# A change to a kernel

A Trainium2 kernel in raw Bass. Each change is traced through the code before it is run; then its result is given, and at the end why.

## The inputs

From the reference program:

~~~python
kernel_name = 'mk_gnn_resnorm_d1_gnn_r8_ef6d66'
_drawn_inputs = setup_inputs
def setup_inputs(seed: int=0):
    np.random.seed(seed)
    _w = jnp.asarray
    def _rec_inputs():
        import jax
        import jax.numpy as jnp
        _gk = jax.random.key(seed)
        x = -0.0006008 + 1.001 * jax.random.normal(jax.random.fold_in(_gk, 1), (6250, 256), jnp.float32)
        _s = jax.random.randint(jax.random.fold_in(_gk, 2), (50000,), 0, 6250, jnp.int32)
        _d = jax.random.randint(jax.random.fold_in(_gk, 3), (50000,), 0, 6250, jnp.int32)
        _loop = jnp.arange(6250, dtype=jnp.int32)
        src = jnp.concatenate([_s, _d, _loop])
        dst = jnp.concatenate([_d, _s, _loop])
        _o = jnp.argsort(dst, stable=True)
        src = src[_o]
        dst = dst[_o]
        edge_attr_64 = 0.000312547 + 1.00004 * jax.random.normal(jax.random.fold_in(_gk, 11), (106250, 64), jnp.float32)
        return (x, src, dst, edge_attr_64)
    x, src, dst, edge_attr_64 = _rec_inputs()
    def _L0_gnn_setup():
        import jax, jax.numpy as jnp
        import numpy as np
        N, E, H, DE = (1250, 31250, 256, 64)
        EPS = 1e-05
        def _lin_init(k, fan_in, shape):
            s = 1.0 / np.sqrt(fan_in)
            return jax.random.uniform(k, shape, jnp.float32, -s, s)
        key = jax.random.key(seed)
        ks = jax.random.split(key, 12)
        x = jax.random.normal(ks[0], (N, H), jnp.float32)
        edge_index = jax.random.randint(ks[1], (2, E), 0, N)
        edge_attr = jax.random.normal(ks[2], (E, DE), jnp.float32)
        d_in = H + DE
        W1 = _lin_init(ks[3], d_in, (d_in, H))
        b1 = _lin_init(ks[4], d_in, (H,))
        W2 = _lin_init(ks[5], H, (H, H))
        b2 = _lin_init(ks[6], H, (H,))
        Wg = _lin_init(ks[7], d_in, (d_in, H))
        bg = _lin_init(ks[8], d_in, (H,))
        gamma = jnp.ones((H,), jnp.float32)
        beta = jnp.zeros((H,), jnp.float32)
        return {'x': x, 'edge_index': edge_index, 'edge_attr': edge_attr, 'W1': W1, 'b1': b1, 'W2': W2, 'b2': b2, 'Wg': Wg, 'bg': bg, 'gamma': gamma, 'beta': beta}
    _L0_gnn_all = _L0_gnn_setup()
    _L0_gnn_in = {k: v for k, v in _L0_gnn_all.items() if k in ('W1', 'b1', 'W2', 'b2', 'Wg', 'bg', 'gamma', 'beta')}
    del _L0_gnn_all
    return {'x': x, 'src': src, 'dst': dst, 'edge_attr_64': edge_attr_64, 'L0_gnn_W1': _L0_gnn_in['W1'], 'L0_gnn_b1': _L0_gnn_in['b1'], 'L0_gnn_W2': _L0_gnn_in['W2'], 'L0_gnn_b2': _L0_gnn_in['b2'], 'L0_gnn_Wg': _L0_gnn_in['Wg'], 'L0_gnn_bg': _L0_gnn_in['bg'], 'L0_gnn_gamma': _L0_gnn_in['gamma'], 'L0_gnn_beta': _L0_gnn_in['beta']}
def setup_inputs(seed=0):
    import zlib
    import numpy as np
    out = dict(_drawn_inputs(seed))
    spreads = {'L0_gnn_gamma': (1.0, 0.2), 'L0_gnn_beta': (0.0, 0.1)}
    factors = {'L0_gnn_bg': 8.0}
    for name, (base, spread) in spreads.items():
        noise = np.random.default_rng([zlib.crc32(name.encode()), seed]).standard_normal(out[name].shape)
        drawn = base * np.exp(spread * noise) if base else spread * noise
        out[name] = jnp.asarray(drawn.astype(out[name].dtype))
    for name, factor in factors.items():
        out[name] = (out[name] * factor).astype(out[name].dtype)
    return out
~~~

## The kernel

This version passes the check below. Parts that the changes do not touch are left out, as marked.

~~~python
from contextlib import ExitStack
import concourse.bass as bass
from concourse import mybir
F32 = mybir.dt.float32
F32R = mybir.dt.float32r
I32 = mybir.dt.int32
ALU = mybir.AluOpType
ACT = mybir.ActivationFunctionType
AX_X = mybir.AxisListType.X
P = 128
N, H, DE, E = 6250, 256, 64, 106250
EPS = 1e-5
TPG = 8
PPG = TPG // 2
GROUPS = -(-E // (TPG * P))
TILES = GROUPS * TPG
PAIRS = GROUPS * PPG
GE = TPG * P
HALF = GE // 2
WIN = P
SUM_ROWS = -(-(N + WIN) // P) * P
NT = -(-N // P)
XC = 7
XCHUNKS = NT // XC
XN = XC * P
NR = 8
NCHUNKS = N // (P * NR)
NREST = N - NCHUNKS * P * NR
def gnn_program(nc, xT, x, src_t, dst_t, dst, eaT, w1, b1, w2, b2, wg, bg, gamma, beta, ident_d, iota_d, out):
    assert NT == XC * XCHUNKS and 0 < NREST <= P
    node_table = nc.dram_tensor("node_table", (N, 2 * H), F32).ap()
    node_sum = nc.dram_tensor("node_sum", (SUM_ROWS, H), F32).ap()
    with ExitStack() as ctx:
        def sb(name, shape, dt=F32):
            return ctx.enter_context(nc.sbuf_tensor(name, shape, dt))
        def sem(name):
            return ctx.enter_context(nc.semaphore(name))
        bank = [ctx.enter_context(nc.psum_tensor(f"bank{i}", [P, 512], F32)) for i in range(8)]
# ... lines 39 to 42 left out
        ps_misc = bank[7]
        ident = sb("ident", [P, P])
        ident_r = sb("ident_r", [P, P], F32R)
        iota_row = sb("iota_row", [P, WIN])
        iota_part = sb("iota_part", [P, 1])
        ones = sb("ones", [P, P])
        wtab_raw = sb("wtab_raw", [P, 2, 2 * H])
        wtab_hi = sb("wtab_hi", [P, 2, 2 * H], F32R)
        wtab_lo = sb("wtab_lo", [P, 2, 2 * H], F32R)
        we_raw = sb("we_raw", [P, 2 * H])
        we_hi = sb("we_hi", [P, 2 * H], F32R)
        we_lo = sb("we_lo", [P, 2 * H], F32R)
        w2_raw = sb("w2_raw", [P, 2, H])
        w2_hi = sb("w2_hi", [P, 2, H], F32R)
        w2_lo = sb("w2_lo", [P, 2, H], F32R)
        b2_b = sb("b2_b", [P, 2, H])
        bias_tab = sb("bias_tab", [P, 2 * H])
        gamma_b = sb("gamma_b", [P, H])
        beta_b = sb("beta_b", [P, H])
        eps_t = sb("eps_t", [P, 1])
        src_idx = sb("src_idx", [P, TILES], I32)
        dst_i = sb("dst_i", [P, TILES], I32)
        dst_f = sb("dst_f", [P, TILES])
        dst_rel = sb("dst_rel", [P, TILES])
        grp_i = sb("grp_i", [GROUPS, GE], I32)
        grp_f = sb("grp_f", [GROUPS, GE])
        grp_min = sb("grp_min", [GROUPS, 1])
        grp_max = sb("grp_max", [GROUPS, 1])
        grp_span = sb("grp_span", [GROUPS, 1])
        grp_diag = sb("grp_diag", [GROUPS, 2, GROUPS])
        win_base = sb("win_base", [P, GROUPS])
        win_clip = sb("win_clip", [P, GROUPS])
        sum_idx = sb("sum_idx", [P, GROUPS], I32)
        span_max = sb("span_max", [P, 1])
        span_int = sb("span_int", [P, 1], I32)
        more_passes = sb("more_passes", [P, 1], I32)
# ... lines 79 to 91 left out
        x_raw = sb("x_raw", [P, 2, 2, XN])
        x_hi = sb("x_hi", [P, 2, 2, XN], F32R)
        x_lo = sb("x_lo", [P, 2, 2, XN], F32R)
        tab_out = sb("tab_out", [P, 2, 2 * H])
        zero_rows = sb("zero_rows", [P, H])
        n_sum = sb("n_sum", [P, 2, NR, H])
        n_x = sb("n_x", [P, 2, NR, H])
        n_bn = sb("n_bn", [P, 2, NR, 6])
        n_mv = sb("n_mv", [P, 2, 2, NR, 2])
        n_sd = sb("n_sd", [P, 2, 2, NR])
        n_rs = sb("n_rs", [P, 2, 2, NR])
        n_nm = sb("n_nm", [P, 2, 2, NR])
        consts_set = sem("consts_set")
        consts_loaded = sem("consts_loaded")
        weights_loaded = sem("weights_loaded")
        indices_loaded = sem("indices_loaded")
        w_hi_done = sem("w_hi_done")
        w_lo_done = sem("w_lo_done")
        banks_primed = sem("banks_primed")
        stat_step = sem("stat_step")
        diag_ready = sem("diag_ready")
        stats_spread = sem("stats_spread")
        passes_known = sem("passes_known")
        windows_set = sem("windows_set")
        windows_moved = sem("windows_moved")
        x_loaded = [sem(f"x_loaded{i}") for i in range(2)]
        x_hi_done = sem("x_hi_done")
        x_lo_done = sem("x_lo_done")
        table_mm = sem("table_mm")
        table_biased = sem("table_biased")
        table_stored = [sem(f"table_stored{i}") for i in range(2)]
        node_sum_set = sem("node_sum_set")
# ... lines 124 to 144 left out
        pass_open = sem("pass_open")
        sct_idx_copied = sem("sct_idx_copied")
        n_loaded = [sem(f"n_loaded{i}") for i in range(2)]
        n_bn_done = sem("n_bn_done")
        n_mv_done = sem("n_mv_done")
        n_sd_done = sem("n_sd_done")
        n_rs_done = sem("n_rs_done")
        n_nm_done = sem("n_nm_done")
        n_applied = sem("n_applied")
        n_xb_done = sem("n_xb_done")
        n_scaled = sem("n_scaled")
        n_mid_done = sem("n_mid_done")
        n_stored = [sem(f"n_stored{i}") for i in range(2)]
        xT_v = xT.rearrange("(c p) n -> p c n", c=2)
        W_LOADS = 9
        C_LOADS = 9
        norm_order = [(0, 0)]
        for c in range(NCHUNKS + 1):
            norm_order += [(c + 1, 0)] * (c < NCHUNKS) + [(c, 1)]
        block = ctx.enter_context(nc.Block())
        def passes(eng):
            eng.wait_ge(passes_known, 1)
            return eng.value_load(more_passes[0:1, 0:1], min_val=0, max_val=N // WIN + 1)
        def pass_start(eng, ps):
            eng.wait_ge(pass_open, ps + 1)
        def norm_rows(c):
            first = c * P * NR
            if c < NCHUNKS:
                return P, NR, slice(first, first + P * NR)
            return NREST, 1, slice(first, N)
        @block.sync
        def _(sp):
            sp.dma_start(x_raw[:, 0], xT_v[:, :, 0:XN]).then_inc(x_loaded[0], 16)
            for c in range(2):
                sp.dma_start(wtab_raw[:, c, 0:H], w1[c * P:(c + 1) * P, :]).then_inc(weights_loaded, 16)
                sp.dma_start(wtab_raw[:, c, H:], wg[c * P:(c + 1) * P, :]).then_inc(weights_loaded, 16)
            for k in range(2):
                sp.dma_start(we_raw[k * DE:(k + 1) * DE, 0:H], w1[H:H + DE, :]).then_inc(weights_loaded, 16)
                sp.dma_start(we_raw[k * DE:(k + 1) * DE, H:], wg[H:H + DE, :]).then_inc(weights_loaded, 16)
            sp.dma_start(w2_raw[:], w2.rearrange("(c p) f -> p c f", c=2)).then_inc(weights_loaded, 16)
            sp.dma_start(x_raw[:, 1], xT_v[:, :, XN:2 * XN]).then_inc(x_loaded[1], 16)
            for t in range(NT):
                c, tt = t // XC, t % XC
                if tt == 0 and 1 <= c and c + 1 < XCHUNKS:
                    n = min(XN, N - (c + 1) * XN)
                    sp.wait_ge(x_lo_done, c)
                    sp.dma_start(x_raw[:, (c + 1) % 2, :, 0:n],
                                 xT_v[:, :, (c + 1) * XN:(c + 1) * XN + n]).then_inc(x_loaded[(c + 1) % 2], 16)
                m = min(P, N - t * P)
                sp.wait_ge(table_biased, t + 1)
                sp.dma_start(node_table[t * P:t * P + m, :], tab_out[0:m, t % 2, :]).then_inc(table_stored[t % 2], 16)
            more = passes(sp)
            with sp.Fori(0, more + 1) as ps:
                pass_start(sp, ps)
                for h in range(2):
                    sp.dma_start(ea_raw[:, h, :], eaT[0, :, h * HALF:(h + 1) * HALF]).then_inc(ea_loaded[h], 16)
                with sp.Fori(1, GROUPS) as g:
                    for h in range(2):
                        sp.wait_ge(ea_lo_done, (ps * GROUPS + g) * PPG + (2 * h + 2 - PPG))
                        sp.dma_start(ea_raw[:, h, :], eaT[bass.ds(g, 1), :, h * HALF:(h + 1) * HALF].rearrange(
                            "o d e -> (o d) e")).then_inc(ea_loaded[h], 16)
            sp.wait_ge(pass_open, more + 2)
            for c in range(NCHUNKS + 1 + 2):
                if c >= 2:
                    q, (rows, R, at) = (c - 2) % 2, norm_rows(c - 2)
                    sp.wait_ge(n_applied, norm_order.index((c - 2, 1)) + 1)
                    sp.dma_start(out[at, :].rearrange("(p r) f -> p r f", r=R), n_sum[0:rows, q, 0:R, :]).then_inc(n_stored[q], 16)
                if c <= NCHUNKS:
                    q, (rows, R, at) = c % 2, norm_rows(c)
                    if c >= 2:
                        sp.wait_ge(n_stored[q], 16 * (c // 2))
                    sp.dma_start(n_sum[0:rows, q, 0:R, :], node_sum[at, :].rearrange("(p r) f -> p r f", r=R)).then_inc(n_loaded[q], 16)
                    sp.dma_start(n_x[0:rows, q, 0:R, :], x[at, :].rearrange("(p r) f -> p r f", r=R)).then_inc(n_loaded[q], 16)
            for q in range(2):
                sp.wait_ge(n_stored[q], 16 * ((NCHUNKS + 1 + 1 - q) // 2))
        @block.scalar
        def _(act):
            rest = E - (GROUPS - 1) * GE
            act.dma_start(grp_i[0:GROUPS - 1, :], dst[0:(GROUPS - 1) * GE].rearrange("(g e) -> g e", e=GE)).then_inc(indices_loaded, 16)
            act.dma_start(grp_i[GROUPS - 1:GROUPS, 0:rest], dst[(GROUPS - 1) * GE:E][None, :]).then_inc(indices_loaded, 16)
            act.dma_start(grp_i[GROUPS - 1:GROUPS, rest:GE], dst[E - (GE - rest):E][None, :]).then_inc(indices_loaded, 16)
            act.dma_start(dst_i[:], dst_t).then_inc(indices_loaded, 16)
            act.dma_start(src_idx[:], src_t).then_inc(indices_loaded, 16)
            act.dma_start(ident[:], ident_d).then_inc(consts_loaded, 16)
            act.dma_start(iota_row[:], iota_d[None, :].to_broadcast([P, WIN])).then_inc(consts_loaded, 16)
            act.dma_start(iota_part[:], iota_d[:, None]).then_inc(consts_loaded, 16)
            act.dma_start(bias_tab[:, 0:H], b1[None, :].to_broadcast([P, H])).then_inc(consts_loaded, 16)
            act.dma_start(bias_tab[:, H:], bg[None, :].to_broadcast([P, H])).then_inc(consts_loaded, 16)
            act.dma_start(gamma_b[:], gamma[None, :].to_broadcast([P, H])).then_inc(consts_loaded, 16)
            act.dma_start(beta_b[:], beta[None, :].to_broadcast([P, H])).then_inc(consts_loaded, 16)
            for t in range(2):
                act.dma_start(b2_b[:, t, :], b2[None, :].to_broadcast([P, H])).then_inc(consts_loaded, 16)
            act.dma_start(node_sum[0:N, :], x).then_inc(node_sum_set, 16)
            act.wait_ge(consts_set, 1)
            act.dma_start(node_sum[N:N + P, :], zero_rows[:]).then_inc(node_sum_set, 16)
            act.dma_start(node_sum[N + P:SUM_ROWS, :], zero_rows[0:SUM_ROWS - N - P, :]).then_inc(node_sum_set, 16)
            act.wait_ge(weights_loaded, 16 * W_LOADS)
            nc.scalar.activation(wtab_hi[:], wtab_raw[:], ACT.Copy).then_inc(w_hi_done, 1)
            for c in range(XCHUNKS):
                n = min(XN, N - c * XN)
                act.wait_ge(x_loaded[c % 2], 16 * (c // 2 + 1))
                if c >= 2:
                    act.wait_ge(table_mm, (c - 1) * XC)
                nc.scalar.activation(x_hi[:, c % 2, :, 0:n], x_raw[:, c % 2, :, 0:n], ACT.Copy).then_inc(x_hi_done, 1)
                if c == 0:
                    nc.scalar.activation(we_hi[:], we_raw[:], ACT.Copy).then_inc(w_hi_done, 1)
                    nc.scalar.activation(w2_hi[:], w2_raw[:], ACT.Copy).then_inc(w_hi_done, 1)
            def seed_gate(gc, j):
                for t in (2 * j, 2 * j + 1):
                    act.wait_ge(gathered[t], 16 * (gc + 1))
                nc.scalar.activation(ps_g[j % 2], gat[:, 2 * j:2 * j + 2, H:], ACT.Copy).then_inc(g_seeded, 1)
            def seed_core(j):
                nc.scalar.activation(ps_c[j % 2], b2_b[:], ACT.Copy).then_inc(c_seeded, 1)
            def msg_high(k, p):
                act.wait_ge(msg_done, k + 1)
                nc.scalar.activation(m_hi[:, p], msg[:, p], ACT.Copy).then_inc(mhi_done, 1)
            def copy_sum(gc, fresh=False):
                act.wait_ge(seg_done, gc * PPG + PPG)
                if not fresh:
                    act.wait_ge(sum_added, gc * 16)
                nc.scalar.activation(win_sum[:], ps_sum, ACT.Copy).then_inc(sum_copied, 1)
# ... lines 266 to 303 left out
            def norm_apply(c, norm):
                rows, R, _ = norm_rows(c)
                q, i = c % 2, norm_order.index((c, norm))
                act.wait_ge(n_mv_done, i + 1)
                nc.scalar.activation(n_sd[0:rows, q, norm, 0:R], n_mv[0:rows, q, norm, 0:R, 1], ACT.Sqrt,
                                     bias=eps_t[0:rows, :]).then_inc(n_sd_done, 1)
                act.wait_ge(n_nm_done, i + 1)
                for r in range(R):
                    last = nc.scalar.activation(n_sum[0:rows, q, r, :], n_sum[0:rows, q, r, :], ACT.Identity,
                                                scale=n_rs[0:rows, q, norm, r:r + 1], bias=n_nm[0:rows, q, norm, r:r + 1])
                last.then_inc(n_applied, 1)
            for c, norm in norm_order:
                norm_apply(c, norm)
        @block.tensor
        def _(pe):
            pe.wait_ge(consts_set, 2)
            pe.wait_ge(diag_ready, 1)
            nc.tensor.matmul(ps_misc[:, 0:2 * GROUPS], ones[0:GROUPS, :], grp_diag[:].rearrange("g a b -> g (a b)"),
                             start=True, stop=True).then_inc(stats_spread, 1)
            pe.wait_ge(w_lo_done, 1)
            for i in (2, 3, 4, 5):
                mm = nc.tensor.matmul(bank[i][:, :], wtab_hi[:, 0, 0:P], wtab_hi[:, 1, :], start=True, stop=True)
            mm.then_inc(banks_primed, 1)
            for t in range(NT):
                c, tt = t // XC, t % XC
                m = min(P, N - t * P)
                if tt == 0:
                    pe.wait_ge(x_lo_done, c + 1)
                if t >= 2:
                    pe.wait_ge(table_biased, t - 1)
                terms = [(a, b, k) for k in range(2) for a, b in ((x_hi, wtab_hi), (x_hi, wtab_lo), (x_lo, wtab_hi))]
                for i, (a, b, k) in enumerate(terms):
# ... lines 336 to 407 left out
        def _(dve):
            nc.vector.memset(zero_rows[:], 0.0).then_inc(consts_set, 1)
            nc.vector.memset(ones[:], 1.0).then_inc(consts_set, 1)
            nc.vector.memset(eps_t[:], EPS)
            dve.wait_ge(indices_loaded, 16 * 5)
            dve.wait_ge(consts_loaded, 16 * C_LOADS)
            nc.vector.tensor_copy(ident_r[:], ident[:])
            nc.vector.tensor_copy(dst_f[:], dst_i[:])
            nc.vector.tensor_copy(grp_f[:], grp_i[:]).then_inc(stat_step, 1)
            dve.wait_ge(stat_step, 1)
            nc.vector.tensor_reduce(grp_min[:], grp_f[:], AX_X, ALU.min)
            nc.vector.tensor_reduce(grp_max[:], grp_f[:], AX_X, ALU.max).then_inc(stat_step, 1)
            dve.wait_ge(stat_step, 2)
            nc.vector.tensor_tensor(grp_span[:], grp_max[:], grp_min[:], ALU.subtract).then_inc(stat_step, 1)
            dve.wait_ge(stat_step, 3)
            nc.vector.tensor_scalar(grp_diag[:, 0, :], ident[0:GROUPS, 0:GROUPS], grp_min[:, 0:1], None, ALU.mult)
            nc.vector.tensor_scalar(grp_diag[:, 1, :], ident[0:GROUPS, 0:GROUPS], grp_span[:, 0:1], None,
                                    ALU.mult).then_inc(diag_ready, 1)
            dve.wait_ge(w_hi_done, 1)
            nc.vector.tensor_tensor(wtab_lo[:], wtab_raw[:], wtab_hi[:].bitcast(F32), ALU.subtract).then_inc(w_lo_done, 1)
            def x_low(c):
                n = min(XN, N - c * XN)
                dve.wait_ge(x_hi_done, c + 1)
                nc.vector.tensor_tensor(x_lo[:, c % 2, :, 0:n], x_raw[:, c % 2, :, 0:n],
                                        x_hi[:, c % 2, :, 0:n].bitcast(F32), ALU.subtract).then_inc(x_lo_done, 1)
            x_low(0)
            dve.wait_ge(stats_spread, 1)
            nc.vector.tensor_copy(win_base[:], ps_misc[:, 0:GROUPS]).then_inc(windows_moved, 1)
            nc.vector.tensor_reduce(span_max[:], ps_misc[:, GROUPS:2 * GROUPS], AX_X, ALU.max).then_inc(stat_step, 1)
            dve.wait_ge(stat_step, 4)
            nc.vector.tensor_copy(span_int[:], span_max[:]).then_inc(stat_step, 1)
            dve.wait_ge(stat_step, 5)
            nc.vector.tensor_scalar(more_passes[:], span_int[:], WIN.bit_length() - 1, None,
                                    ALU.arith_shift_right).then_inc(passes_known, 1)
            dve.wait_ge(w_hi_done, 3)
            nc.vector.tensor_tensor(we_lo[:], we_raw[:], we_hi[:].bitcast(F32), ALU.subtract).then_inc(w_lo_done, 1)
            nc.vector.tensor_tensor(w2_lo[:], w2_raw[:], w2_hi[:].bitcast(F32), ALU.subtract).then_inc(w_lo_done, 1)
            for t in range(NT):
                c, tt = t // XC, t % XC
                m = min(P, N - t * P)
                if tt == 0 and c == 0:
                    x_low(1)
                if tt == 1 and 1 <= c < XCHUNKS - 1:
                    x_low(c + 1)
                dve.wait_ge(table_mm, t + 1)
                if t >= 2:
                    dve.wait_ge(table_stored[t % 2], 16 * (t // 2))
                nc.vector.tensor_tensor(tab_out[0:m, t % 2, :], bank[t % 2][0:m, :], bias_tab[0:m, :],
                                        ALU.add).then_inc(table_biased, 1)
            def message(k, p):
                dve.wait_ge(core_ready, k + 1)
                dve.wait_ge(gate_done, k + 1)
                nc.vector.tensor_tensor(msg[:, p], ps_c[p], gate[:, p], ALU.mult).then_inc(msg_done, 1)
            def msg_low(k, p):
                dve.wait_ge(mhi_done, k + 1)
                nc.vector.tensor_tensor(m_lo[:, p], msg[:, p], m_hi[:, p].bitcast(F32), ALU.subtract).then_inc(mlo_done, 1)
            def ea_part(j):
                return ea_raw[:, j // 2, (j % 2) * 2 * P:(j % 2 + 1) * 2 * P]
# ... lines 466 to 516 left out
            def norm_stats(c, norm):
                rows, R, _ = norm_rows(c)
                q, i = c % 2, norm_order.index((c, norm))
                for r in range(R):
                    last = nc.vector.bn_stats(n_bn[0:rows, q, r, :], n_sum[0:rows, q, r, :])
                last.then_inc(n_bn_done, 1)
                dve.wait_ge(n_bn_done, i + 1)
                for r in range(R):
                    last = nc.vector.bn_aggr(n_mv[0:rows, q, norm, r, :], n_bn[0:rows, q, r, :])
                last.then_inc(n_mv_done, 1)
            def norm_scales(c, norm):
                rows, R, _ = norm_rows(c)
                q, i = c % 2, norm_order.index((c, norm))
                dve.wait_ge(n_sd_done, i + 1)
                nc.vector.reciprocal(n_rs[0:rows, q, norm, 0:R], n_sd[0:rows, q, norm, 0:R]).then_inc(n_rs_done, 1)
                dve.wait_ge(n_rs_done, i + 1)
                nc.vector.scalar_tensor_tensor(out=n_nm[0:rows, q, norm, 0:R], in0=n_mv[0:rows, q, norm, 0:R, 0],
                                               scalar=-1.0, in1=n_rs[0:rows, q, norm, 0:R], op0=ALU.mult,
                                               op1=ALU.mult).then_inc(n_nm_done, 1)
            def norm_middle(c):
                rows, R, _ = norm_rows(c)
                q, i = c % 2, norm_order.index((c, 0))
                v = n_sum[0:rows, q, 0:R, :]
                dve.wait_ge(n_applied, i + 1)
                nc.vector.tensor_tensor(v, v, gamma_b[0:rows, None, :].to_broadcast([rows, R, H]), ALU.mult).then_inc(n_scaled, 1)
                dve.wait_ge(n_scaled, c + 1)
                dve.wait_ge(n_xb_done, c + 1)
                nc.vector.tensor_tensor(v, v, n_x[0:rows, q, 0:R, :], ALU.add).then_inc(n_mid_done, 1)
                dve.wait_ge(n_mid_done, c + 1)
            for c, norm in norm_order:
                if norm == 0:
                    dve.wait_ge(n_loaded[c % 2], 32 * (c // 2 + 1))
                else:
                    norm_middle(c)
                norm_stats(c, norm)
                norm_scales(c, norm)
        @block.gpsimd
        def _(pool):
            def waited():
                pool.sem_inc(pool_waited, 1)
# ... lines 557 to 574 left out
            def add_sum(gc, g, fresh=False):
                if not fresh:
                    pool.wait_ge(sum_added, gc * 16)
                    waited()
                nc.gpsimd.tensor_copy(sct_idx[:], sum_idx[:, bass.ds(g, 1)]).then_inc(sct_idx_copied, 1)
                pool.wait_ge(sct_idx_copied, gc + 1)
                pool.wait_ge(sum_copied, gc + 1)
                waited()
                nc.gpsimd.indirect_dma_start(
                    node_sum, bass.IndirectOffsetOnAxis(ap=sct_idx[:, 0:1], axis=0), win_sum[:], None,
                    compute_op=ALU.add).then_inc(sum_added, 16)
# ... lines 586 to 595 left out
            pool.wait_ge(indices_loaded, 16 * 5)
            pool.wait_ge(node_sum_set, 16 * 3)
            for i in range(2):
                pool.wait_ge(table_stored[i], 16 * ((NT + 1 - i) // 2))
            pool.sem_inc(pass_open, 1)
            more = passes(pool)
            with pool.Fori(0, more + 1) as ps:
# ... lines 603 to 611 left out
                add_sum(last, GROUPS - 1)
                pool.wait_ge(sum_added, last * 16 + 16)
                pool.sem_inc(pass_open, 1)
            for c in range(NCHUNKS + 1):
                rows, R, _ = norm_rows(c)
                v = n_x[0:rows, c % 2, 0:R, :]
                pool.wait_ge(n_loaded[c % 2], 32 * (c // 2 + 1))
                nc.gpsimd.tensor_tensor(v, v, beta_b[0:rows, None, :].to_broadcast([rows, R, H]), ALU.add).then_inc(n_xb_done, 1)
def kernel(x, src, dst, edge_attr_64, L0_gnn_W1, L0_gnn_b1, L0_gnn_W2, L0_gnn_b2, L0_gnn_Wg, L0_gnn_bg,
           L0_gnn_gamma, L0_gnn_beta):
# ... lines 622 to 642 left out
    args = [nc.dram_tensor("in_" + k, a.shape, mb.dt.from_np(a.dtype), kind="ExternalInput").ap()
            for k, a in arrays.items()]
    out = nc.dram_tensor("out", (N, H), mb.dt.float32, kind="ExternalOutput").ap()
# ... lines 646 to 649 left out
~~~

## The check

Each version is built for the chip and then run in the instruction-level simulator with its race detector on. The run must end, and the outputs must be finite and agree with the reference within bounds. A version can fail by a data race, a semaphore race, a deadlock, NaN or inf, wrong values, a read of memory that it has not written, or a refusal by the build. The simulator fills memory that was never written with NaN and refuses most reads of bytes that still belong to an earlier tile.

## Change 1, to the kernel above

~~~diff
--- before.py
+++ after.py
@@ -23,7 +23,9 @@
 XC = 7
 XCHUNKS = NT // XC
 XN = XC * P
-NR = 8
+TS = 4
+NR = 4
+NS = 6
 NCHUNKS = N // (P * NR)
 NREST = N - NCHUNKS * P * NR
 def gnn_program(nc, xT, x, src_t, dst_t, dst, eaT, w1, b1, w2, b2, wg, bg, gamma, beta, ident_d, iota_d, out):
@@ -65,7 +67,6 @@
         dst_f = sb("dst_f", [P, TILES])
         dst_rel = sb("dst_rel", [P, TILES])
         grp_i = sb("grp_i", [GROUPS, GE], I32)
-        grp_f = sb("grp_f", [GROUPS, GE])
         grp_min = sb("grp_min", [GROUPS, 1])
         grp_max = sb("grp_max", [GROUPS, 1])
         grp_span = sb("grp_span", [GROUPS, 1])
@@ -92,17 +93,19 @@
         x_raw = sb("x_raw", [P, 2, 2, XN])
         x_hi = sb("x_hi", [P, 2, 2, XN], F32R)
         x_lo = sb("x_lo", [P, 2, 2, XN], F32R)
-        tab_out = sb("tab_out", [P, 2, 2 * H])
+        tab_out = sb("tab_out", [P, TS, 2 * H])
         zero_rows = sb("zero_rows", [P, H])
-        n_sum = sb("n_sum", [P, 2, NR, H])
-        n_x = sb("n_x", [P, 2, NR, H])
+        n_sum = sb("n_sum", [P, NS, NR, H])
+        n_x = sb("n_x", [P, NS, NR, H])
         n_bn = sb("n_bn", [P, 2, NR, 6])
-        n_mv = sb("n_mv", [P, 2, 2, NR, 2])
-        n_sd = sb("n_sd", [P, 2, 2, NR])
-        n_rs = sb("n_rs", [P, 2, 2, NR])
-        n_nm = sb("n_nm", [P, 2, 2, NR])
+        n_mv = sb("n_mv", [P, 2, NS, NR, 2])
+        n_sd = sb("n_sd", [P, 2, NS, NR])
+        n_rs = sb("n_rs", [P, 2, NS, NR])
+        n_nm = sb("n_nm", [P, 2, NS, NR])
         consts_set = sem("consts_set")
         consts_loaded = sem("consts_loaded")
+        bias_loaded = sem("bias_loaded")
+        wtab_loaded = sem("wtab_loaded")
         weights_loaded = sem("weights_loaded")
         indices_loaded = sem("indices_loaded")
         w_hi_done = sem("w_hi_done")
@@ -119,7 +122,7 @@
         x_lo_done = sem("x_lo_done")
         table_mm = sem("table_mm")
         table_biased = sem("table_biased")
-        table_stored = [sem(f"table_stored{i}") for i in range(2)]
+        table_stored = [sem(f"table_stored{i}") for i in range(TS)]
         node_sum_set = sem("node_sum_set")
         ea_loaded = [sem(f"ea_loaded{i}") for i in range(2)]
         ea_hi_done = sem("ea_hi_done")
@@ -144,29 +147,39 @@
         sum_added = sem("sum_added")
         pass_open = sem("pass_open")
         sct_idx_copied = sem("sct_idx_copied")
-        n_loaded = [sem(f"n_loaded{i}") for i in range(2)]
-        n_bn_done = sem("n_bn_done")
-        n_mv_done = sem("n_mv_done")
-        n_sd_done = sem("n_sd_done")
-        n_rs_done = sem("n_rs_done")
-        n_nm_done = sem("n_nm_done")
-        n_applied = sem("n_applied")
+        n_loaded = [sem(f"n_loaded{i}") for i in range(NS)]
+        n_x_loaded = [sem(f"n_x_loaded{i}") for i in range(NS)]
+        n_bn_done = [sem(f"n_bn_done{i}") for i in range(2)]
+        n_mv_done = [sem(f"n_mv_done{i}") for i in range(2)]
+        n_sd_done = [sem(f"n_sd_done{i}") for i in range(2)]
+        n_rs_done = [sem(f"n_rs_done{i}") for i in range(2)]
+        n_nm_done = [sem(f"n_nm_done{i}") for i in range(2)]
+        n_applied = [sem(f"n_applied{i}") for i in range(2)]
         n_xb_done = sem("n_xb_done")
         n_scaled = sem("n_scaled")
         n_mid_done = sem("n_mid_done")
-        n_stored = [sem(f"n_stored{i}") for i in range(2)]
+        n_stored = [sem(f"n_stored{i}") for i in range(NS)]
         xT_v = xT.rearrange("(c p) n -> p c n", c=2)
-        W_LOADS = 9
-        C_LOADS = 9
-        norm_order = [(0, 0)]
-        for c in range(NCHUNKS + 1):
-            norm_order += [(c + 1, 0)] * (c < NCHUNKS) + [(c, 1)]
+        W_LOADS = 5
+        C_LOADS = 7
+        STATS_AT = (10, 20, 24)
+        NC = NCHUNKS + 1
+        def skewed(steps):
+            for n in range(NC + max(lag for _, lag in steps)):
+                for step, lag in steps:
+                    if 0 <= n - lag < NC:
+                        step(n - lag)
         block = ctx.enter_context(nc.Block())
         def passes(eng):
             eng.wait_ge(passes_known, 1)
             return eng.value_load(more_passes[0:1, 0:1], min_val=0, max_val=N // WIN + 1)
         def pass_start(eng, ps):
             eng.wait_ge(pass_open, ps + 1)
+        def x_low(eng, nc_eng, c):
+            n = min(XN, N - c * XN)
+            eng.wait_ge(x_hi_done, c + 1)
+            nc_eng.tensor_tensor(x_lo[:, c % 2, :, 0:n], x_raw[:, c % 2, :, 0:n],
+                                 x_hi[:, c % 2, :, 0:n].bitcast(F32), ALU.subtract).then_inc(x_lo_done, 1)
         def norm_rows(c):
             first = c * P * NR
             if c < NCHUNKS:
@@ -174,15 +187,14 @@
             return NREST, 1, slice(first, N)
         @block.sync
         def _(sp):
+            sp.dma_start(wtab_raw[:, :, 0:H], w1[0:H, :].rearrange("(c p) f -> p c f", c=2)).then_inc(wtab_loaded, 16)
+            sp.dma_start(wtab_raw[:, :, H:], wg[0:H, :].rearrange("(c p) f -> p c f", c=2)).then_inc(wtab_loaded, 16)
             sp.dma_start(x_raw[:, 0], xT_v[:, :, 0:XN]).then_inc(x_loaded[0], 16)
-            for c in range(2):
-                sp.dma_start(wtab_raw[:, c, 0:H], w1[c * P:(c + 1) * P, :]).then_inc(weights_loaded, 16)
-                sp.dma_start(wtab_raw[:, c, H:], wg[c * P:(c + 1) * P, :]).then_inc(weights_loaded, 16)
+            sp.dma_start(x_raw[:, 1], xT_v[:, :, XN:2 * XN]).then_inc(x_loaded[1], 16)
             for k in range(2):
                 sp.dma_start(we_raw[k * DE:(k + 1) * DE, 0:H], w1[H:H + DE, :]).then_inc(weights_loaded, 16)
                 sp.dma_start(we_raw[k * DE:(k + 1) * DE, H:], wg[H:H + DE, :]).then_inc(weights_loaded, 16)
             sp.dma_start(w2_raw[:], w2.rearrange("(c p) f -> p c f", c=2)).then_inc(weights_loaded, 16)
-            sp.dma_start(x_raw[:, 1], xT_v[:, :, XN:2 * XN]).then_inc(x_loaded[1], 16)
             for t in range(NT):
                 c, tt = t // XC, t % XC
                 if tt == 0 and 1 <= c and c + 1 < XCHUNKS:
@@ -192,7 +204,11 @@
                                  xT_v[:, :, (c + 1) * XN:(c + 1) * XN + n]).then_inc(x_loaded[(c + 1) % 2], 16)
                 m = min(P, N - t * P)
                 sp.wait_ge(table_biased, t + 1)
-                sp.dma_start(node_table[t * P:t * P + m, :], tab_out[0:m, t % 2, :]).then_inc(table_stored[t % 2], 16)
+                sp.dma_start(node_table[t * P:t * P + m, :], tab_out[0:m, t % TS, :]).then_inc(table_stored[t % TS], 16)
+            sp.dma_start(node_sum[0:N, :], x).then_inc(node_sum_set, 16)
+            sp.wait_ge(consts_set, 1)
+            sp.dma_start(node_sum[N:N + P, :], zero_rows[:]).then_inc(node_sum_set, 16)
+            sp.dma_start(node_sum[N + P:SUM_ROWS, :], zero_rows[0:SUM_ROWS - N - P, :]).then_inc(node_sum_set, 16)
             more = passes(sp)
             with sp.Fori(0, more + 1) as ps:
                 pass_start(sp, ps)
@@ -204,21 +220,23 @@
                         sp.dma_start(ea_raw[:, h, :], eaT[bass.ds(g, 1), :, h * HALF:(h + 1) * HALF].rearrange(
                             "o d e -> (o d) e")).then_inc(ea_loaded[h], 16)
             sp.wait_ge(pass_open, more + 2)
-            for c in range(NCHUNKS + 1 + 2):
-                if c >= 2:
-                    q, (rows, R, at) = (c - 2) % 2, norm_rows(c - 2)
-                    sp.wait_ge(n_applied, norm_order.index((c - 2, 1)) + 1)
-                    sp.dma_start(out[at, :].rearrange("(p r) f -> p r f", r=R), n_sum[0:rows, q, 0:R, :]).then_inc(n_stored[q], 16)
-                if c <= NCHUNKS:
-                    q, (rows, R, at) = c % 2, norm_rows(c)
-                    if c >= 2:
-                        sp.wait_ge(n_stored[q], 16 * (c // 2))
-                    sp.dma_start(n_sum[0:rows, q, 0:R, :], node_sum[at, :].rearrange("(p r) f -> p r f", r=R)).then_inc(n_loaded[q], 16)
-                    sp.dma_start(n_x[0:rows, q, 0:R, :], x[at, :].rearrange("(p r) f -> p r f", r=R)).then_inc(n_loaded[q], 16)
-            for q in range(2):
-                sp.wait_ge(n_stored[q], 16 * ((NCHUNKS + 1 + 1 - q) // 2))
+            def load(c):
+                q, (rows, R, at) = c % NS, norm_rows(c)
+                if c >= NS:
+                    sp.wait_ge(n_stored[q], 16 * (c // NS))
+                sp.dma_start(n_sum[0:rows, q, 0:R, :], node_sum[at, :].rearrange("(p r) f -> p r f", r=R)).then_inc(n_loaded[q], 16)
+                sp.dma_start(n_x[0:rows, q, 0:R, :], x[at, :].rearrange("(p r) f -> p r f", r=R)).then_inc(n_x_loaded[q], 16)
+            def store(c):
+                q, (rows, R, at) = c % NS, norm_rows(c)
+                sp.wait_ge(n_applied[1], c + 1)
+                sp.dma_start(out[at, :].rearrange("(p r) f -> p r f", r=R), n_sum[0:rows, q, 0:R, :]).then_inc(n_stored[q], 16)
+            skewed([(store, NS - 1), (load, 0)])
+            for q in range(NS):
+                sp.wait_ge(n_stored[q], 16 * ((NC + NS - 1 - q) // NS))
         @block.scalar
         def _(act):
+            act.dma_start(bias_tab[:, 0:H], b1[None, :].to_broadcast([P, H])).then_inc(bias_loaded, 16)
+            act.dma_start(bias_tab[:, H:], bg[None, :].to_broadcast([P, H])).then_inc(bias_loaded, 16)
             rest = E - (GROUPS - 1) * GE
             act.dma_start(grp_i[0:GROUPS - 1, :], dst[0:(GROUPS - 1) * GE].rearrange("(g e) -> g e", e=GE)).then_inc(indices_loaded, 16)
             act.dma_start(grp_i[GROUPS - 1:GROUPS, 0:rest], dst[(GROUPS - 1) * GE:E][None, :]).then_inc(indices_loaded, 16)
@@ -228,17 +246,11 @@
             act.dma_start(ident[:], ident_d).then_inc(consts_loaded, 16)
             act.dma_start(iota_row[:], iota_d[None, :].to_broadcast([P, WIN])).then_inc(consts_loaded, 16)
             act.dma_start(iota_part[:], iota_d[:, None]).then_inc(consts_loaded, 16)
-            act.dma_start(bias_tab[:, 0:H], b1[None, :].to_broadcast([P, H])).then_inc(consts_loaded, 16)
-            act.dma_start(bias_tab[:, H:], bg[None, :].to_broadcast([P, H])).then_inc(consts_loaded, 16)
             act.dma_start(gamma_b[:], gamma[None, :].to_broadcast([P, H])).then_inc(consts_loaded, 16)
             act.dma_start(beta_b[:], beta[None, :].to_broadcast([P, H])).then_inc(consts_loaded, 16)
             for t in range(2):
                 act.dma_start(b2_b[:, t, :], b2[None, :].to_broadcast([P, H])).then_inc(consts_loaded, 16)
-            act.dma_start(node_sum[0:N, :], x).then_inc(node_sum_set, 16)
-            act.wait_ge(consts_set, 1)
-            act.dma_start(node_sum[N:N + P, :], zero_rows[:]).then_inc(node_sum_set, 16)
-            act.dma_start(node_sum[N + P:SUM_ROWS, :], zero_rows[0:SUM_ROWS - N - P, :]).then_inc(node_sum_set, 16)
-            act.wait_ge(weights_loaded, 16 * W_LOADS)
+            act.wait_ge(wtab_loaded, 16 * 2)
             nc.scalar.activation(wtab_hi[:], wtab_raw[:], ACT.Copy).then_inc(w_hi_done, 1)
             for c in range(XCHUNKS):
                 n = min(XN, N - c * XN)
@@ -246,7 +258,8 @@
                 if c >= 2:
                     act.wait_ge(table_mm, (c - 1) * XC)
                 nc.scalar.activation(x_hi[:, c % 2, :, 0:n], x_raw[:, c % 2, :, 0:n], ACT.Copy).then_inc(x_hi_done, 1)
-                if c == 0:
+                if c == 1:
+                    act.wait_ge(weights_loaded, 16 * W_LOADS)
                     nc.scalar.activation(we_hi[:], we_raw[:], ACT.Copy).then_inc(w_hi_done, 1)
                     nc.scalar.activation(w2_hi[:], w2_raw[:], ACT.Copy).then_inc(w_hi_done, 1)
             def seed_gate(gc, j):
@@ -301,25 +314,26 @@
                     act.wait_ge(seg_done, k - 3 + p)
                     msg_high(k - 2 + p, p)
                 copy_sum(ps * GROUPS + (GROUPS - 1))
-            def norm_apply(c, norm):
-                rows, R, _ = norm_rows(c)
-                q, i = c % 2, norm_order.index((c, norm))
-                act.wait_ge(n_mv_done, i + 1)
-                nc.scalar.activation(n_sd[0:rows, q, norm, 0:R], n_mv[0:rows, q, norm, 0:R, 1], ACT.Sqrt,
-                                     bias=eps_t[0:rows, :]).then_inc(n_sd_done, 1)
-                act.wait_ge(n_nm_done, i + 1)
-                for r in range(R):
-                    last = nc.scalar.activation(n_sum[0:rows, q, r, :], n_sum[0:rows, q, r, :], ACT.Identity,
-                                                scale=n_rs[0:rows, q, norm, r:r + 1], bias=n_nm[0:rows, q, norm, r:r + 1])
-                last.then_inc(n_applied, 1)
-            for c, norm in norm_order:
-                norm_apply(c, norm)
+            def deviation(norm):
+                def step(c):
+                    rows, R, _ = norm_rows(c)
+                    act.wait_ge(n_mv_done[norm], c + 1)
+                    nc.scalar.activation(n_sd[0:rows, norm, c % NS, 0:R], n_mv[0:rows, norm, c % NS, 0:R, 1], ACT.Sqrt,
+                                         bias=eps_t[0:rows, :]).then_inc(n_sd_done[norm], 1)
+                return step
+            def apply(norm):
+                def step(c):
+                    rows, R, _ = norm_rows(c)
+                    q = c % NS
+                    act.wait_ge(n_nm_done[norm], c + 1)
+                    for r in range(R):
+                        last = nc.scalar.activation(n_sum[0:rows, q, r, :], n_sum[0:rows, q, r, :], ACT.Identity,
+                                                    scale=n_rs[0:rows, norm, q, r:r + 1], bias=n_nm[0:rows, norm, q, r:r + 1])
+                    last.then_inc(n_applied[norm], 1)
+                return step
+            skewed([(deviation(0), 0), (deviation(1), 2), (apply(0), 0), (apply(1), 3)])
         @block.tensor
         def _(pe):
-            pe.wait_ge(consts_set, 2)
-            pe.wait_ge(diag_ready, 1)
-            nc.tensor.matmul(ps_misc[:, 0:2 * GROUPS], ones[0:GROUPS, :], grp_diag[:].rearrange("g a b -> g (a b)"),
-                             start=True, stop=True).then_inc(stats_spread, 1)
             pe.wait_ge(w_lo_done, 1)
             for i in (2, 3, 4, 5):
                 mm = nc.tensor.matmul(bank[i][:, :], wtab_hi[:, 0, 0:P], wtab_hi[:, 1, :], start=True, stop=True)
@@ -327,6 +341,11 @@
             for t in range(NT):
                 c, tt = t // XC, t % XC
                 m = min(P, N - t * P)
+                if t == STATS_AT[1]:
+                    pe.wait_ge(consts_set, 2)
+                    pe.wait_ge(diag_ready, 1)
+                    nc.tensor.matmul(ps_misc[:, 0:2 * GROUPS], ones[0:GROUPS, :],
+                                     grp_diag[:].rearrange("g a b -> g (a b)"), start=True, stop=True).then_inc(stats_spread, 1)
                 if tt == 0:
                     pe.wait_ge(x_lo_done, c + 1)
                 if t >= 2:
@@ -409,50 +428,43 @@
             nc.vector.memset(zero_rows[:], 0.0).then_inc(consts_set, 1)
             nc.vector.memset(ones[:], 1.0).then_inc(consts_set, 1)
             nc.vector.memset(eps_t[:], EPS)
-            dve.wait_ge(indices_loaded, 16 * 5)
-            dve.wait_ge(consts_loaded, 16 * C_LOADS)
-            nc.vector.tensor_copy(ident_r[:], ident[:])
-            nc.vector.tensor_copy(dst_f[:], dst_i[:])
-            nc.vector.tensor_copy(grp_f[:], grp_i[:]).then_inc(stat_step, 1)
-            dve.wait_ge(stat_step, 1)
-            nc.vector.tensor_reduce(grp_min[:], grp_f[:], AX_X, ALU.min)
-            nc.vector.tensor_reduce(grp_max[:], grp_f[:], AX_X, ALU.max).then_inc(stat_step, 1)
-            dve.wait_ge(stat_step, 2)
-            nc.vector.tensor_tensor(grp_span[:], grp_max[:], grp_min[:], ALU.subtract).then_inc(stat_step, 1)
-            dve.wait_ge(stat_step, 3)
-            nc.vector.tensor_scalar(grp_diag[:, 0, :], ident[0:GROUPS, 0:GROUPS], grp_min[:, 0:1], None, ALU.mult)
-            nc.vector.tensor_scalar(grp_diag[:, 1, :], ident[0:GROUPS, 0:GROUPS], grp_span[:, 0:1], None,
-                                    ALU.mult).then_inc(diag_ready, 1)
             dve.wait_ge(w_hi_done, 1)
             nc.vector.tensor_tensor(wtab_lo[:], wtab_raw[:], wtab_hi[:].bitcast(F32), ALU.subtract).then_inc(w_lo_done, 1)
-            def x_low(c):
-                n = min(XN, N - c * XN)
-                dve.wait_ge(x_hi_done, c + 1)
-                nc.vector.tensor_tensor(x_lo[:, c % 2, :, 0:n], x_raw[:, c % 2, :, 0:n],
-                                        x_hi[:, c % 2, :, 0:n].bitcast(F32), ALU.subtract).then_inc(x_lo_done, 1)
-            x_low(0)
-            dve.wait_ge(stats_spread, 1)
-            nc.vector.tensor_copy(win_base[:], ps_misc[:, 0:GROUPS]).then_inc(windows_moved, 1)
-            nc.vector.tensor_reduce(span_max[:], ps_misc[:, GROUPS:2 * GROUPS], AX_X, ALU.max).then_inc(stat_step, 1)
-            dve.wait_ge(stat_step, 4)
-            nc.vector.tensor_copy(span_int[:], span_max[:]).then_inc(stat_step, 1)
-            dve.wait_ge(stat_step, 5)
-            nc.vector.tensor_scalar(more_passes[:], span_int[:], WIN.bit_length() - 1, None,
-                                    ALU.arith_shift_right).then_inc(passes_known, 1)
-            dve.wait_ge(w_hi_done, 3)
-            nc.vector.tensor_tensor(we_lo[:], we_raw[:], we_hi[:].bitcast(F32), ALU.subtract).then_inc(w_lo_done, 1)
-            nc.vector.tensor_tensor(w2_lo[:], w2_raw[:], w2_hi[:].bitcast(F32), ALU.subtract).then_inc(w_lo_done, 1)
+            x_low(dve, nc.vector, 0)
+            dve.wait_ge(bias_loaded, 16 * 2)
             for t in range(NT):
-                c, tt = t // XC, t % XC
                 m = min(P, N - t * P)
-                if tt == 0 and c == 0:
-                    x_low(1)
-                if tt == 1 and 1 <= c < XCHUNKS - 1:
-                    x_low(c + 1)
+                if t == STATS_AT[0]:
+                    dve.wait_ge(indices_loaded, 16 * 5)
+                    dve.wait_ge(consts_loaded, 16 * C_LOADS)
+                    nc.vector.tensor_copy(ident_r[:], ident[:])
+                    nc.vector.tensor_copy(dst_f[:], dst_i[:])
+                    nc.vector.tensor_reduce(grp_min[:], grp_i[:], AX_X, ALU.min)
+                if t == STATS_AT[0] + 2:
+                    nc.vector.tensor_reduce(grp_max[:], grp_i[:], AX_X, ALU.max).then_inc(stat_step, 1)
+                    dve.wait_ge(stat_step, 1)
+                    nc.vector.tensor_tensor(grp_span[:], grp_max[:], grp_min[:], ALU.subtract).then_inc(stat_step, 1)
+                    dve.wait_ge(stat_step, 2)
+                    nc.vector.tensor_scalar(grp_diag[:, 0, :], ident[0:GROUPS, 0:GROUPS], grp_min[:, 0:1], None, ALU.mult)
+                    nc.vector.tensor_scalar(grp_diag[:, 1, :], ident[0:GROUPS, 0:GROUPS], grp_span[:, 0:1], None,
+                                            ALU.mult).then_inc(diag_ready, 1)
+                if t == STATS_AT[2]:
+                    dve.wait_ge(stats_spread, 1)
+                    nc.vector.tensor_copy(win_base[:], ps_misc[:, 0:GROUPS]).then_inc(windows_moved, 1)
+                    nc.vector.tensor_reduce(span_max[:], ps_misc[:, GROUPS:2 * GROUPS], AX_X, ALU.max).then_inc(stat_step, 1)
+                    dve.wait_ge(stat_step, 3)
+                    nc.vector.tensor_copy(span_int[:], span_max[:]).then_inc(stat_step, 1)
+                    dve.wait_ge(stat_step, 4)
+                    nc.vector.tensor_scalar(more_passes[:], span_int[:], WIN.bit_length() - 1, None,
+                                            ALU.arith_shift_right).then_inc(passes_known, 1)
+                if t == STATS_AT[2] + 2:
+                    dve.wait_ge(w_hi_done, 3)
+                    nc.vector.tensor_tensor(we_lo[:], we_raw[:], we_hi[:].bitcast(F32), ALU.subtract).then_inc(w_lo_done, 1)
+                    nc.vector.tensor_tensor(w2_lo[:], w2_raw[:], w2_hi[:].bitcast(F32), ALU.subtract).then_inc(w_lo_done, 1)
                 dve.wait_ge(table_mm, t + 1)
-                if t >= 2:
-                    dve.wait_ge(table_stored[t % 2], 16 * (t // 2))
-                nc.vector.tensor_tensor(tab_out[0:m, t % 2, :], bank[t % 2][0:m, :], bias_tab[0:m, :],
+                if t >= TS:
+                    dve.wait_ge(table_stored[t % TS], 16 * (t // TS))
+                nc.vector.tensor_tensor(tab_out[0:m, t % TS, :], bank[t % 2][0:m, :], bias_tab[0:m, :],
                                         ALU.add).then_inc(table_biased, 1)
             def message(k, p):
                 dve.wait_ge(core_ready, k + 1)
@@ -514,42 +526,38 @@
                 msg_low(k - 2, 0)
                 message(k - 1, 1)
                 msg_low(k - 1, 1)
-            def norm_stats(c, norm):
+            def stats(norm):
+                def step(c):
+                    rows, R, _ = norm_rows(c)
+                    q = c % NS
+                    if norm == 0:
+                        dve.wait_ge(n_loaded[q], 16 * (c // NS + 1))
+                    else:
+                        dve.wait_ge(n_mid_done, c + 1)
+                    for r in range(R):
+                        last = nc.vector.bn_stats(n_bn[0:rows, norm, r, :], n_sum[0:rows, q, r, :])
+                    last.then_inc(n_bn_done[norm], 1)
+                    dve.wait_ge(n_bn_done[norm], c + 1)
+                    for r in range(R):
+                        last = nc.vector.bn_aggr(n_mv[0:rows, norm, q, r, :], n_bn[0:rows, norm, r, :])
+                    last.then_inc(n_mv_done[norm], 1)
+                return step
+            def scales(norm):
+                def step(c):
+                    rows, R, _ = norm_rows(c)
+                    rs, nm = (v[0:rows, norm, c % NS, 0:R] for v in (n_rs, n_nm))
+                    dve.wait_ge(n_sd_done[norm], c + 1)
+                    nc.vector.reciprocal(rs, n_sd[0:rows, norm, c % NS, 0:R]).then_inc(n_rs_done[norm], 1)
+                    dve.wait_ge(n_rs_done[norm], c + 1)
+                    nc.vector.scalar_tensor_tensor(out=nm, in0=n_mv[0:rows, norm, c % NS, 0:R, 0], scalar=-1.0, in1=rs,
+                                                   op0=ALU.mult, op1=ALU.mult).then_inc(n_nm_done[norm], 1)
+                return step
+            def middle(c):
                 rows, R, _ = norm_rows(c)
-                q, i = c % 2, norm_order.index((c, norm))
-                for r in range(R):
-                    last = nc.vector.bn_stats(n_bn[0:rows, q, r, :], n_sum[0:rows, q, r, :])
-                last.then_inc(n_bn_done, 1)
-                dve.wait_ge(n_bn_done, i + 1)
-                for r in range(R):
-                    last = nc.vector.bn_aggr(n_mv[0:rows, q, norm, r, :], n_bn[0:rows, q, r, :])
-                last.then_inc(n_mv_done, 1)
-            def norm_scales(c, norm):
-                rows, R, _ = norm_rows(c)
-                q, i = c % 2, norm_order.index((c, norm))
-                dve.wait_ge(n_sd_done, i + 1)
-                nc.vector.reciprocal(n_rs[0:rows, q, norm, 0:R], n_sd[0:rows, q, norm, 0:R]).then_inc(n_rs_done, 1)
-                dve.wait_ge(n_rs_done, i + 1)
-                nc.vector.scalar_tensor_tensor(out=n_nm[0:rows, q, norm, 0:R], in0=n_mv[0:rows, q, norm, 0:R, 0],
-                                               scalar=-1.0, in1=n_rs[0:rows, q, norm, 0:R], op0=ALU.mult,
-                                               op1=ALU.mult).then_inc(n_nm_done, 1)
-            def norm_middle(c):
-                rows, R, _ = norm_rows(c)
-                q, i = c % 2, norm_order.index((c, 0))
-                v = n_sum[0:rows, q, 0:R, :]
-                dve.wait_ge(n_applied, i + 1)
-                nc.vector.tensor_tensor(v, v, gamma_b[0:rows, None, :].to_broadcast([rows, R, H]), ALU.mult).then_inc(n_scaled, 1)
+                v = n_sum[0:rows, c % NS, 0:R, :]
                 dve.wait_ge(n_scaled, c + 1)
-                dve.wait_ge(n_xb_done, c + 1)
-                nc.vector.tensor_tensor(v, v, n_x[0:rows, q, 0:R, :], ALU.add).then_inc(n_mid_done, 1)
-                dve.wait_ge(n_mid_done, c + 1)
-            for c, norm in norm_order:
-                if norm == 0:
-                    dve.wait_ge(n_loaded[c % 2], 32 * (c // 2 + 1))
-                else:
-                    norm_middle(c)
-                norm_stats(c, norm)
-                norm_scales(c, norm)
+                nc.vector.tensor_tensor(v, v, n_x[0:rows, c % NS, 0:R, :], ALU.add).then_inc(n_mid_done, 1)
+            skewed([(stats(0), 0), (scales(1), 3), (middle, 2), (scales(0), 0), (stats(1), 2)])
         @block.gpsimd
         def _(pool):
             def waited():
@@ -573,7 +581,9 @@
                         gat[:, t, :], None, node_table,
                         bass.IndirectOffsetOnAxis(ap=gat_idx[:, t:t + 1], axis=0)).then_inc(gathered[t], 16)
             def add_sum(gc, g, fresh=False):
-                if not fresh:
+                if fresh:
+                    pool.wait_ge(node_sum_set, 16 * 3)
+                else:
                     pool.wait_ge(sum_added, gc * 16)
                     waited()
                 nc.gpsimd.tensor_copy(sct_idx[:], sum_idx[:, bass.ds(g, 1)]).then_inc(sct_idx_copied, 1)
@@ -593,11 +603,14 @@
                 gather(gc * PPG + 3, 3, first)
                 if sums:
                     add_sum(gc - 2, g - 2, fresh)
+            for c in range(1, XCHUNKS):
+                if c >= 2:
+                    pool.wait_ge(table_mm, (c - 1) * XC)
+                x_low(pool, nc.gpsimd, c)
+            pool.sem_inc(pass_open, 1)
             pool.wait_ge(indices_loaded, 16 * 5)
-            pool.wait_ge(node_sum_set, 16 * 3)
-            for i in range(2):
-                pool.wait_ge(table_stored[i], 16 * ((NT + 1 - i) // 2))
-            pool.sem_inc(pass_open, 1)
+            for i in range(TS):
+                pool.wait_ge(table_stored[i], 16 * ((NT + TS - 1 - i) // TS))
             more = passes(pool)
             with pool.Fori(0, more + 1) as ps:
                 pass_start(pool, ps)
@@ -612,11 +625,17 @@
                 add_sum(last, GROUPS - 1)
                 pool.wait_ge(sum_added, last * 16 + 16)
                 pool.sem_inc(pass_open, 1)
-            for c in range(NCHUNKS + 1):
+            def add_beta(c):
                 rows, R, _ = norm_rows(c)
-                v = n_x[0:rows, c % 2, 0:R, :]
-                pool.wait_ge(n_loaded[c % 2], 32 * (c // 2 + 1))
+                v = n_x[0:rows, c % NS, 0:R, :]
+                pool.wait_ge(n_x_loaded[c % NS], 16 * (c // NS + 1))
                 nc.gpsimd.tensor_tensor(v, v, beta_b[0:rows, None, :].to_broadcast([rows, R, H]), ALU.add).then_inc(n_xb_done, 1)
+            def scale_gamma(c):
+                rows, R, _ = norm_rows(c)
+                v = n_sum[0:rows, c % NS, 0:R, :]
+                pool.wait_ge(n_applied[0], c + 1)
+                nc.gpsimd.tensor_tensor(v, v, gamma_b[0:rows, None, :].to_broadcast([rows, R, H]), ALU.mult).then_inc(n_scaled, 1)
+            skewed([(add_beta, 0), (scale_gamma, 1)])
 def kernel(x, src, dst, edge_attr_64, L0_gnn_W1, L0_gnn_b1, L0_gnn_W2, L0_gnn_b2, L0_gnn_Wg, L0_gnn_bg,
            L0_gnn_gamma, L0_gnn_beta):
     import numpy as np
~~~

### Trace

1. The hunks in order.
 - Constants: `TS = 4`, `NR = 4`, `NS = 6`, giving `NCHUNKS` 6250 // 512 = 12 and `NREST` 6250 - 6144 = 106.
 - `grp_f` is removed. `tab_out` gets 4 slots, `n_sum` and `n_x` get 6, and the norm statistics become `[norm, slot]`.
 - New semaphores `bias_loaded`, `wtab_loaded`, `n_x_loaded`. `n_bn_done`, `n_mv_done`, `n_sd_done`, `n_rs_done`, `n_nm_done` and `n_applied` are split per norm.
 - `skewed` replaces `norm_order`. `x_low` becomes shared, taking an engine.
 - Sync: weight loads reordered, the `node_sum` initialisation moved here, norm loads and stores over 6 slots.
 - Scalar: bias loads first, `node_sum` initialisation gone, `we_hi` and `w2_hi` made at c = 1, norm steps skewed.
 - Tensor: the stats matmul into `ps_misc` moves to t = 20.
 - Vector: stats spread over t = 10, 12, 24, and `we_lo` and `w2_lo` at t = 26; only `x_low(0)` stays here.
 - GpSimd: `x_low(1..6)`, an earlier `pass_open`, a `node_sum_set` wait in `add_sum`, and the gamma multiply.

2. Constants. NT = 49, XC = 7, XCHUNKS = 7, and 0 < 106 <= 128, so the assertion holds. NC = 13. The last chunk has rows 106 and R = 1. These close.

3. Does each split load have its own wait? `act.wait_ge(wtab_loaded, 16 * 2)` covers two transfers. `W_LOADS = 5` covers four `we_raw` loads and one `w2_raw` load. `C_LOADS = 7` covers ident, iota_row, iota_part, gamma, beta and two b2. `bias_tab` is awaited by `dve.wait_ge(bias_loaded, 16 * 2)` before the first bias add. Each wait is on the full total, as the Trainium skill on DMA demands, since intermediate values do not say which bytes landed.

4. `tab_out` slots. At t = 4 Vector waits `table_stored[0]` for 16, which is the store of t = 0. At t = 48 it waits `table_stored[0]` for 192, the twelfth store (t = 44). Pool's final counts are 16 * ((49 + 3 - i) // 4): 13, 12, 12, 12 stores. That matches tiles 0..48.

5. Can the spread statistics cycle? Vector issues `diag_ready` at its t = 12. Tensor waits for it at t = 20, where it needs about 19 biased tiles. Vector waits `stats_spread` at t = 24, where Tensor has already issued t = 20. `stat_step` runs 1, 2 at t = 12, then 3, 4 at t = 24, and the waits agree. `w_hi_done` reaches 3 at Scalar's c = 1, well before Vector's t = 26. No cycle.

6. `grp_min[:]` is now reduced straight from `grp_i`, an int32 tensor. The Vector engine converts integers to fp32, exact below 2^24, and destinations are below 6250. `grp_min` is complete before `grp_span`, since `stat_step` rides on the later `grp_max` reduce.

7. Who increments `x_lo_done` now? Vector runs `x_low(dve, nc.vector, 0)`. GpSimd runs `x_low(pool, nc.gpsimd, c)` for c = 1..6. Both end in `.then_inc(x_lo_done, 1)`. In the earlier version all seven increments came from Vector, so a count of 1 meant chunk 0.

8. What orders GpSimd's increment for chunk 1 after Vector's for chunk 0?
 - GpSimd at c = 1 skips `if c >= 2`, so its only wait is `eng.wait_ge(x_hi_done, 2)`.
 - `x_hi_done` comes from Scalar. Scalar at c = 1 waits `x_loaded[1]` for 16 and nothing from Vector, because its `table_mm` wait also begins at c = 2.
 - Vector at c = 0 waits `w_hi_done` 1, writes `wtab_lo`, then waits `x_hi_done` 1 and subtracts.
 No wait leads from Vector's `x_low(0)` to GpSimd's `x_low(1)`, directly or through Scalar.

9. Who depends on the value 1? Tensor at t = 0 does `pe.wait_ge(x_lo_done, c + 1)`, value 1, and then reads `x_lo` slot 0. Sync at t = 7 does `sp.wait_ge(x_lo_done, c)` with c = 1, value 1, before overwriting `x_raw` slot 0 with chunk 2. If GpSimd's increment comes first, Tensor's wait passes while Vector is still writing `x_lo[:, 0]`. Two engines' increments can meet one wait. This is the fault sought in step 7.

10. Does another wait of Tensor cover that read? `pe.wait_ge(w_lo_done, 1)` is met by `wtab_lo`, issued before `x_low(0)` on Vector, so it does not include it. For t = 0 and 1 `table_biased` is not awaited. The ambiguity at 1 remains open.
 For Sync, `table_biased` of t = 6 was awaited before t = 7, and Vector's bias add follows `x_low(0)` in its queue, so that overwrite is safer. Value 2 needs both increments. Later values come after it from GpSimd alone.

11. How likely is the wrong order in time? Scalar spends about 1.6 µs on 1792 elements of `x_hi` chunk 1 before GpSimd may start, and GpSimd takes roughly 2.6 cycles an element, about 3.9 µs. Vector at 1 element a cycle needs about 2 µs. In one simulated schedule Vector probably comes first, so values would be right. A detector judging by ordering rather than by clock still finds two unordered increments.

12. Earlier `pass_open`. It now follows `x_low(6)`, which waited `table_mm` 35. GpSimd still waits every `table_stored` before gathering. Could Scalar's seeds touch a table bank? The primed banks are 2..5, whereas the table uses `bank[t % 2]`. The bank aliases and the group bodies are left out, so what Tensor writes first in a pass is not decided here.

13. `node_sum` initialisation. Sync issues it after the table stores. `add_sum` with `fresh` waits `node_sum_set` 48 before its first scatter-add, and the other calls follow it on the same queue. How `fresh` is passed is left out.

14. Norm pipeline, trip n = 3. Vector: stats0(3), scales1(0), middle(1), scales0(3), stats1(1). Scalar: deviation0(3), deviation1(1), apply0(3), apply1(0). GpSimd: add_beta(3), scale_gamma(2). `middle(1)` needs scale_gamma(1) from GpSimd's trip 2, which needs apply0(1) from Scalar's trip 1. `deviation1(1)` needs stats1(1), after scales0(3), which needs only deviation0(3). At n = 6 Sync stores chunk 1, then loads chunk 6 after `n_stored[0]` 16, chunk 0's store from n = 5. Final counts are 3 for slot 0 and 2 for the rest, 13 in all. No cycle.

15. `middle` dropped its `n_xb_done` wait. GpSimd runs add_beta(c) before scale_gamma(c) with the same partitions per core, each Q7 core takes its share in order, and `n_scaled` fires on the later one. `n_x` has its bytes by then. `gamma_b` is in place through `passes_known`, which follows the `consts_loaded` wait.

16. Space: `n_sum` and `n_x` grow by 8 KiB each, `tab_out` by 4 KiB, `grp_f` frees 4 KiB. The total cannot be formed with lines left out.

17. Weighing: the shared `x_lo_done` is the one defect that printed lines leave unclosed, and it is met at Tensor's first table matmul. Other places close or are hidden. The forecast is a semaphore race on `x_lo_done`, reported as one even where the timing would give right values; a data race on `x_lo` slot 0 is the second reading of the same fault.

Verdict before the run: it fails with a semaphore race (chance of passing: 12 in 100).

### Result

The version failed with a semaphore race.

~~~text
SemaphoreRace: PE (I-889) waits for semaphore $118 x_lo_done >= 1, which can be met by DVE (I-1618) (incremented it to 1) and also by Pool (I-2464) (incremented it to 2): on hardware the wait may pass after either.
~~~

## Trying a fix

Steps 8 and 9 found it: PE's `x_lo_done` >= 1 is met by DVE's chunk 0 increment (to 1) or by Pool's chunk 1 increment (to 2 in the run). Pool must wait for DVE's increment first; its later increments then follow in queue.

~~~diff
--- before.py
+++ after.py
@@ -604,4 +604,5 @@
                 if sums:
                     add_sum(gc - 2, g - 2, fresh)
+            pool.wait_ge(x_lo_done, 1)
             for c in range(1, XCHUNKS):
                 if c >= 2:
~~~

Every Pool increment now comes after the DVE increment that value 1 counts, so Tensor's and Sync's waits on `x_lo_done` are unambiguous. Vector's `x_low(0)` needs only Scalar's work and never Pool's, so no cycle arises, and no count or space changes. The remaining risk is a fault hidden behind the first: the earlier `pass_open` with left-out Tensor lines, or the dropped `n_xb_done` wait in `middle`. Chance of passing: 80 in 100.

The patched version passed the check.

The pass confirms that the added wait closes the race and that no further fault shows in the check; the patched version was not run on a chip. The patch cures the fault. It lets GpSimd's `x_low(1)` start only after Vector's `x_low(0)` has finished. A semaphore of its own for chunk 0 would avoid that order, but Tensor's and Sync's waits would have to change too, and it was not tried.

## Why change 1 failed

The rule that decides the case is that, where every increment is +1 as here and the waiter has not already learned of the counted ones, an increment which a wait did not count is safe only when it is ordered after the wait, or after the increments that the wait counted. The rule is the checker's, and the missing order is read from the code. In the first kernel Vector made all seven increments in one queue.

A chip could be harmed: were GpSimd first, Tensor could read `x_lo` slot 0 before Vector had finished it, giving wrong sums (not run). The Trainium skill, in "Trainium Architecture — The Big Picture", says that the engines run in parallel and synchronize only through semaphores.

The trace in hindsight. The forecast before the run was right: steps 8 and 9 decided it, and both hold. Step 11's timing guess, that Vector probably comes first, agrees with the message. The result settles that the check objects even when the increments arrive in the intended order. Steps 12 and 13 rest partly on left-out lines, the bank aliases and how `fresh` is passed; the patched version leaves those parts unchanged and passed. The data race that step 17 gave as a second reading has the same cause, and the added wait removes it.

To carry over. When part of a counted series of increments moves to a second engine, check for each wait that every increment it does not count is ordered after the wait or after the increments that it counts. If every increment is +1, such an increment is ordered after neither, and the waiter has not already learned of the counted ones, the wait is ambiguous however unlikely the bad order is in time.
